# A change to a kernel

A Trainium2 kernel in Tile for eight cores. Each change is traced through the code before it is run; then its result is given, and at the end why.

## The inputs

From the reference program:

~~~python
kernel_name = 'mk_perceiver_d1_seqx_r8_101271'
~~~

The reference program's inputs, by name, type and shape, before any split over the cores:

~~~text
x: bfloat16 [2, 128, 256]
ctx_2048: bfloat16 [2, 2048, 256]
L0_xattn_Wq: bfloat16 [256, 256]
L0_xattn_Wk: bfloat16 [256, 256]
L0_xattn_Wv: bfloat16 [256, 256]
L0_attn_W_qkv: bfloat16 [256, 768]
L0_attn_b_qkv: bfloat16 [768]
L0_attn_W_out: bfloat16 [256, 256]
L0_attn_b_out: bfloat16 [256]
L0_ffn_gate_w: bfloat16 [64, 256]
L0_ffn_w_gate_up: bfloat16 [64, 352, 256]
L0_ffn_w_down: bfloat16 [64, 256, 176]
L0_ffn_ws_gate_up: bfloat16 [704, 256]
L0_ffn_ws_down: bfloat16 [256, 352]
~~~

## The kernel

This version passes the check below.

~~~python
import math
import concourse.bass as bass
from concourse import mybir
from concourse.bass import MemoryType
from concourse.masks import make_identity
from contextlib import ExitStack
BF = mybir.dt.bfloat16
F32 = mybir.dt.float32
ACT = mybir.ActivationFunctionType
ALU = mybir.AluOpType
AX = mybir.AxisListType
ET = mybir.EngineType
HG = ("core_b", "hbm")
ALL8 = ("core_a", "core_b", "hbm")
def input_shard_spec():
    return {
        "x": ("core_a", None, None),
        "ctx_2048": ("core_a", None, None),
        "L0_xattn_Wk": (HG, None),
        "L0_xattn_Wv": (HG, None),
        "L0_attn_W_qkv": (None, HG),
        "L0_attn_b_qkv": (HG,),
        "L0_ffn_w_gate_up": (ALL8, None, None),
        "L0_ffn_w_down": (ALL8, None, None),
    }
def bc(ap, axis, n):
    ap = ap.unsqueeze(axis)
    shape = list(ap.shape)
    shape[axis] = n
    return ap.to_broadcast(shape)
def kernel(tc, ins, outs):
    with ExitStack() as es:
        _kernel(tc, ins, outs, es)
def _kernel(tc, ins, outs, es):
    nc = tc.nc
    full = lambda h: h[tuple(slice(None) for _ in h.shape)]
    ins = {n: full(h) for n, h in ins.items()}
    out = full(outs[0])
    x_d, ctx_d = ins["x"], ins["ctx_2048"]
    groups = [list(range(8))]
    cst = es.enter_context(tc.tile_pool(name="cst", bufs=1))
    wrk = es.enter_context(tc.tile_pool(name="wrk", bufs=2))
    es.enter_context(tc.manual_schedule(engines={ET.PE, ET.Activation, ET.DVE, ET.SP, ET.Pool}))
    xs = cst.tile([128, 256], BF, name="xs")
    wkv = cst.tile([128, 2, 128], BF, name="wkv")
    wq = cst.tile([128, 2, 256], BF, name="wq")
    ctxT = cst.tile([128, 2, 2048], BF, name="ctxT")
    starts, chunks = [0, 2, 4, 8, 12], [2, 2, 4, 4, 4]
    def load_ctx(t, n):
        r = slice(t * 128, (t + n) * 128)
        nc.sync.dma_start_transpose(out=ctxT[:, :, r], in_=ctx_d[0, r, :])
    nc.scalar.dma_start(out=wq[:], in_=ins["L0_xattn_Wq"].rearrange("(o p) d -> p o d", p=128))
    nc.scalar.preload_act_table_set("natural_log_exp_and_others")
    nc.sync.dma_start(out=xs[:], in_=x_d[0])
    nc.sync.dma_start(out=wkv[:, 1, :], in_=ins["L0_xattn_Wv"].rearrange("r (h d) -> (r h) d", h=2))
    nc.gpsimd.dma_start(out=wkv[:, 0, :], in_=ins["L0_xattn_Wk"].rearrange("r (h d) -> (r h) d", h=2))
    load_ctx(0, 4)
    load_ctx(4, 4)
    load_ctx(8, 8)
    ps = es.enter_context(tc.tile_pool(name="ps", bufs=1, space=MemoryType.PSUM))
    cnt = [0, 0, 0]
    def bk(b, shape, dt=F32):
        cnt[0] += 1
        return ps.tile(shape, dt, name=f"b{b}_{cnt[0]}", offset=2048 * b, bufs=1)
    def ps_s():
        cnt[1] += 1
        return bk(2 * ((cnt[1] + 1) % 2), [128, 2, 512])
    def ps_tr(shape, dt=BF):
        cnt[2] += 1
        return bk(4 + cnt[2] % 2, shape, dt)
    def ps_pj(shape):
        return bk(6, shape)
    ones = cst.tile([128, 128], BF, name="ones")
    nc.vector.memset(ones[:], 1.0)
    eps5 = cst.tile([128, 1], F32, name="eps5")
    nc.vector.memset(eps5[:], 1e-5)
    eps6 = cst.tile([128, 1], F32, name="eps6")
    nc.vector.memset(eps6[:], 1e-6)
    qh = cst.tile([128, 544], BF, name="qh")
    nc.vector.memset(qh[:], 0.0)
    pid = nc.vector.partition_id()
    grp = pid % 4
    bat = pid // 4
    idf = cst.tile([128, 128], F32, name="idf")
    make_identity(nc, idf[:])
    idb = cst.tile([128, 128], BF, name="idb")
    acc = bk(7, [128, 2, 128])
    def warm(n):
        for _ in range(n):
            nc.tensor.matmul(
                acc[:, 0, :], lhsT=ones[:], rhs=ones[:], start=True, stop=True, skip_group_check=True
            )
    pid_pe = nc.tensor.partition_id()
    bat_pe = pid_pe // 4
    grp_pe = pid_pe % 4
    warm(14)
    wgu_d = ins["L0_ffn_w_gate_up"]
    guT = cst.tile([128, 2, 2, 1408], BF, name="guT")
    wd = cst.tile([128, 2, 8, 176], BF, name="wd")
    wqkv = cst.tile([128, 2, 192], BF, name="wqkv")
    wout = cst.tile([64, 4, 256], BF, name="wout")
    bout = cst.tile([128, 256], BF, name="bout")
    bqkv = cst.tile([128, 192], BF, name="bqkv")
    gw = cst.tile([64, 256], BF, name="gw")
    sguT = cst.tile([128, 2, 704], BF, name="sguT")
    sd = cst.tile([128, 2, 384], BF, name="sd")
    for j in range(2):
        for g in range(2):
            nc.sync.dma_start(
                out=wqkv[64 * g + 32 * j : 64 * g + 32 * j + 32],
                in_=ins["L0_attn_W_qkv"].rearrange("(j k g c) n -> j g c k n", j=2, k=2, g=2)[j, g],
            )
    dr = es.enter_context(tc.tile_pool(name="dr", bufs=1, space=MemoryType.DRAM))
    gun = cst.tile([128, 2, 2816], BF, name="gun")
    nc.sync.dma_start_transpose(out=gun[:], in_=wgu_d.rearrange("e f d -> (e f) d"))
    nc.sync.dma_start_transpose(out=sguT[:], in_=ins["L0_ffn_ws_gate_up"])
    nc.sync.dma_start(out=wout[:], in_=ins["L0_attn_W_out"].rearrange("(g p) n -> p g n", p=64))
    nc.sync.dma_start(out=bqkv[:], in_=ins["L0_attn_b_qkv"].partition_broadcast(128))
    nc.sync.dma_start(out=bout[:], in_=ins["L0_attn_b_out"].partition_broadcast(128))
    nc.sync.dma_start(out=gw[:], in_=ins["L0_ffn_gate_w"])
    for hh in range(2):
        nc.sync.dma_start(
            out=wd[:, hh], in_=ins["L0_ffn_w_down"][:, hh * 128 : (hh + 1) * 128, :].rearrange("e p f -> p e f")
        )
    wsd = ins["L0_ffn_ws_down"].rearrange("(k p) f -> p k f", p=128)
    nc.sync.dma_start(out=sd[:, :, 0:256], in_=wsd[:, :, 0:256])
    nc.sync.dma_start(out=sd[:, :, 288:384], in_=wsd[:, :, 256:352])
    guv = guT[:].rearrange("p k s (e j i) -> p k s i (e j)", e=8, j=16)
    vaug = cst.tile([128, 16, 8, 32], BF, name="vaug")
    for v in range(4):
        nc.gpsimd.memset(vaug[:, 4 * v : 4 * v + 4, :, 8:9], 1.0)
    nc.gpsimd.memset(sd[:, :, 256:288], 0.0)
    qz = cst.tile([128, 4, 512], BF, name="qz")
    nc.gpsimd.memset(qz[:], 0.0)
    vs = cst.tile([128, 4, 17], BF, name="vs")
    qk = cst.tile([128, 2, 4, 32], BF, name="qk")
    wc = cst.tile([128, 2, 192], BF, name="wc")
    st1 = wrk.tile([128, 6], F32, name="st1")
    mv1 = wrk.tile([128, 2], F32, name="mv1")
    nc.vector.bn_stats(st1[:], xs[:])
    nc.vector.bn_aggr(mv1[:], st1[:])
    nc.vector.tensor_copy(idb[:], idf[:])
    xc = wrk.tile([128, 256], BF, name="xc")
    nc.vector.tensor_scalar(xc[:], xs[:], mv1[:, 0:1], None, op0=ALU.subtract)
    epsq = wrk.tile([128, 1], F32, name="epsq")
    def cp(eng, o, i):
        nc.vector.tensor_copy(o, i) if eng == "v" else nc.scalar.copy(o, i)
    kT = cst.tile([128, 8, 128], BF, name="kT")
    U = [dict() for _ in range(5)]
    def stepB(u, pk, t0=0, t1=9):
        for t in range(t0, min(t1, chunks[u])):
            c = (starts[u] + t) * 128
            for k in range(2):
                nc.tensor.matmul(
                    pk[:, t, :], lhsT=ctxT[:, k, c : c + 128], rhs=wkvT[:, k, :], start=(k == 0), stop=(k == 1)
                )
        U[u]["pk"] = pk
    def kview(t, n, s):
        return t.rearrange("p n (h d s) -> p (n h) d s", h=8, s=2)[:, :, :, s]
    def stepB2(u):
        n = chunks[u]
        kv = wrk.tile([128, 4, 128], BF, name="kv")
        nc.vector.tensor_copy(kv[:, 0:n], U[u]["pk"][:, 0:n])
        U[u]["kv"] = kv
    def stepC(u):
        s, n = starts[u], chunks[u]
        kv = U[u]["kv"][:, 0:n]
        ksq = wrk.tile([128, 32, 8], F32, name="ksq")
        nc.gpsimd.tensor_tensor(ksq[:, 0 : 8 * n], kview(kv, n, 0), kview(kv, n, 0), op=ALU.mult)
        nc.gpsimd.tensor_copy(vaug[:, s : s + n, :, 0:8].rearrange("p n h d -> p (n h) d"), kview(kv, n, 1))
        U[u]["ksq"] = ksq
    def stepD(u):
        n = chunks[u]
        ssk = wrk.tile([128, 32], F32, name="ssk", bufs=5)
        nc.vector.tensor_reduce(ssk[:, 0 : 8 * n], U[u]["ksq"][:, 0 : 8 * n], axis=AX.X, op=ALU.add)
        U[u]["ssk"] = ssk
    def stepE(u):
        m = 8 * chunks[u]
        lnk = wrk.tile([128, 32], F32, name="lnk")
        nc.scalar.activation(lnk[:, 0:m], U[u]["ssk"][:, 0:m], ACT.Ln, bias=eps6[:], scale=0.125)
        rk = wrk.tile([128, 32], F32, name="rk", bufs=5)
        nc.scalar.activation(rk[:, 0:m], lnk[:, 0:m], ACT.Exp, scale=-0.5)
        U[u]["rk"] = rk
    def stepF(u, src):
        m = 8 * chunks[u]
        kh = wrk.tile([128, 32, 8], BF, name="kh", bufs=5)
        nc.vector.tensor_tensor(kh[:, 0:m], src, bc(U[u]["rk"][:, 0:m], 2, 8), op=ALU.mult)
        U[u]["kh"] = kh
    def stepG(u):
        s, n = starts[u], chunks[u]
        pkt = bk({1: 4, 2: 4, 3: 5, 4: 5}[u], [128, n // 2, 128], BF)
        khf = U[u]["kh"][:].rearrange("p a d -> p (a d)")
        for t in range(n // 2):
            nc.tensor.transpose(pkt[:, t, :], khf[:, t * 128 : (t + 1) * 128], idb[:])
        nc.vector.tensor_copy(kT[:, s // 2 : (s + n) // 2, :], pkt[:])
    def lnk(u):
        m = 8 * chunks[u]
        U[u]["lnk"] = wrk.tile([128, 32], F32, name="lnk")
        nc.scalar.activation(U[u]["lnk"][:, 0:m], U[u]["ssk"][:, 0:m], ACT.Ln, bias=eps6[:], scale=0.125)
    def rk(u):
        m = 8 * chunks[u]
        U[u]["rk"] = wrk.tile([128, 32], F32, name="rk", bufs=5)
        nc.scalar.activation(U[u]["rk"][:, 0:m], U[u]["lnk"][:, 0:m], ACT.Exp, scale=-0.5)
    wqT = cst.tile([128, 2, 2, 32], BF, name="wqT")
    pwq = bk(0, [128, 4, 32])
    for k in range(2):
        for o in range(2):
            nc.tensor.matmul(
                pwq[:, 2 * k + o, :], lhsT=wq[:, o, k * 128 : (k + 1) * 128], rhs=idb[:, bass.ds(grp_pe * 32, 32)],
                start=True, stop=True,
            )
    p = bk(4, [128, 2, 128], BF)
    for v in range(2):
        nc.tensor.transpose(p[:, v, :], wkv[:, v, :], idb[:])
    pxc = bk(1, [128, 2, 128], BF)
    for k in range(2):
        nc.tensor.transpose(pxc[:, k, :], xc[:, k * 128 : (k + 1) * 128], idb[:])
    warm(4)
    nc.vector.tensor_copy(wqT[:].rearrange("p k o c -> p (k o) c"), pwq[:])
    nc.vector.tensor_scalar(epsq[:], mv1[:, 1:2], 1e-5, 1e-6, op0=ALU.add, op1=ALU.mult)
    xcT = cst.tile([128, 2, 128], BF, name="xcT")
    nc.vector.tensor_copy(xcT[:], pxc[:])
    wkvT = cst.tile([128, 2, 128], BF, name="wkvT")
    nc.scalar.copy(wkvT[:].rearrange("p k (v r) -> p v r k", v=2), p[:].rearrange("p v (r k) -> p v r k", k=2))
    pq = bk(1, [128, 64])
    for k in range(2):
        nc.tensor.matmul(
            pq[:], lhsT=xcT[:, k, :], rhs=wqT[:, k].rearrange("p o c -> p (o c)"), start=(k == 0), stop=(k == 1)
        )
    sq = wrk.tile([128, 64], F32, name="sq")
    nc.scalar.activation(sq[:], pq[:], ACT.Square)
    ssq = wrk.tile([128, 8], F32, name="ssq")
    nc.vector.tensor_reduce(ssq[:], sq[:].rearrange("p (h d) -> p h d", d=8), axis=AX.X, op=ALU.add)
    rq = wrk.tile([128, 8], F32, name="rq")
    pk0 = bk(2, [128, 2, 128])
    stepB(0, pk0)
    pk1 = bk(6, [128, 2, 128])
    stepB(1, pk1)
    def ksqa(u, pk):
        ksq_ = wrk.tile([128, 32, 8], F32, name="ksq")
        m = 8 * chunks[u]
        nc.scalar.activation(ksq_[:, 0:m], kview(pk[:], chunks[u], 0), ACT.Square)
        U[u]["ksq"] = ksq_
    ksqa(0, pk0)
    lnq = wrk.tile([128, 8], F32, name="lnq")
    nc.scalar.activation(lnq[:], ssq[:], ACT.Ln, bias=epsq[:], scale=0.125)
    nc.scalar.activation(rq[:], lnq[:], ACT.Exp, scale=-0.5)
    ksqa(1, pk1)
    stepD(0)
    pk2 = bk(5, [128, 4, 128])
    stepB(2, pk2)
    lnk(0)
    for c in range(2):
        nc.vector.tensor_tensor(
            qh[:].rearrange("p (h x) -> p h x", x=136)[:, :, 64 * c : 64 * c + 64].rearrange(
                "p h (o y) -> p o h y", o=2
            )[:, :, :, 0:8],
            pq[:].rearrange("p (o h d) -> p o h d", o=2, d=8),
            bc(rq[:].rearrange("p (o h) -> p o h", o=2), 3, 8), op=ALU.mult,
        )
    pqT = [bk(0, [128, 2, 128], BF), bk(3, [128, 2, 128], BF)]
    for c in range(4):
        nc.tensor.transpose(pqT[c // 2][:, c % 2, :], qh[:, 128 * c : 128 * c + 128], idb[:])
    rk(0)
    ksqa(2, pk2)
    qbd = cst.tile([128, 4, 128], BF, name="qbd")
    qbdf = qbd[:].rearrange("p h q -> p (h q)")
    def kcopy(u):
        U[u]["kk"] = kk = wrk.tile([128, 32, 8], BF, name="kk")
        nc.vector.tensor_copy(kk[:], kview(U[u]["pk"][:], 4, 0))
    def ksqr(u):
        U[u]["ksq"] = ksq = wrk.tile([128, 32, 8], BF, name="ksqb")
        nc.vector.tensor_tensor(ksq[:], U[u]["kk"][:], U[u]["kk"][:], op=ALU.mult)
    def vcopy(u):
        s, n = starts[u], chunks[u]
        nc.vector.tensor_copy(
            vaug[:, s : s + n, :, 0:8].rearrange("p n h d -> p (n h) d"), kview(U[u]["pk"][:], n, 1)
        )
    stepD(1)
    stepF(0, kview(pk0[:], 2, 0))
    lnk(1)
    nc.scalar.copy(qbd[:, 2:4], pqT[1][:])
    nc.vector.tensor_copy(qbd[:, 0:2], pqT[0][:])
    stepD(2)
    rk(1)
    pkt0 = bk(1, [128, 128], BF)
    nc.tensor.transpose(pkt0[:], U[0]["kh"][:].rearrange("p a d -> p (a d)")[:, 0:128], idb[:])
    nc.vector.tensor_copy(kT[:, 0, :], pkt0[:])
    lnk(2)
    rk(2)
    stepF(1, kview(pk1[:], 2, 0))
    vcopy(0)
    vcopy(1)
    warm(4)
    sps, pts = {}, {}
    def S(t):
        sp = ps_s()
        for j in range(2):
            r = 64 * (t % 2) + 32 * j
            if t < 2:
                nc.tensor.matmul(
                    sp[:, j, :], lhsT=kT[r : r + 32, t // 2, :], rhs=qbdf[r : r + 32, :], start=True, stop=True,
                    tile_position=(r, 0),
                )
            else:
                nc.tensor.matmul(sp[:, j, :], lhsT=kT[:, t // 2, :], rhs=qz[:, r // 32, :], start=True, stop=True)
        sps[t] = sp
    def E(t):
        pt = wrk.tile([128, 2, 4, 128], BF, name="p", bufs=4)
        nc.scalar.activation(pt[:].rearrange("p j h q -> p j (h q)"), sps[t][:], ACT.Exp, scale=float(8 ** -0.5))
        pts[t] = pt
    pv = acc[:, 0, 0:72].rearrange("p (j h d) -> p j h d", j=2, h=4)
    def PV(t):
        for j in range(2):
            for h in range(4):
                nc.tensor.matmul(
                    pv[:, j, h, :], lhsT=pts[t][:, j, h, :], rhs=vaug[:, t, 4 * j + h, 0:9],
                    start=(t == 0 and j == 0 and h == 0), stop=(t == 15), skip_group_check=True,
                )
    wdf = wd[:].rearrange("p h e f -> p h (e f)")
    wdT = cst.tile([128, 11, 256], BF, name="wdT")
    wsdT = cst.tile([128, 3, 256], BF, name="wsdT")
    gwT = cst.tile([128, 2, 64], BF, name="gwT")
    def trS(bank):
        p = bk(bank, [128, 3, 2, 128], BF)
        for c in range(3):
            for k in range(2):
                nc.tensor.transpose(p[:, c, k, :], sd[:, k, 128 * c : 128 * c + 128], idb[:])
        nc.scalar.copy(wsdT[:].rearrange("p c (k h) -> p c k h", k=2), p[:])
    def trG(bank):
        p = bk(bank, [128, 2, 64], BF)
        for k in range(2):
            nc.tensor.transpose(p[:, k, :], gw[:, k * 128 : (k + 1) * 128], idb[0:64, 0:64])
        nc.scalar.copy(gwT[:], p[:])
    x1 = cst.tile([128, 8, 64], BF, name="x1")
    def stepBh(u, h):
        if "pk" not in U[u]:
            U[u]["pk"] = bk({3: 6, 4: 4}[u], [128, 4, 128])
        stepB(u, U[u]["pk"], h, h + 1)
    def stepV(u, eng):
        s, n = starts[u], chunks[u]
        eng.tensor_copy(
            vaug[:, s : s + n, :, 0:8].rearrange("p n h d -> p (n h) d"), kview(U[u]["kv"][:, 0:n], n, 1)
        )
    def stepC2(u):
        n = chunks[u]
        ksq = wrk.tile([128, 32, 8], BF, name="ksqb")
        k_ = kview(U[u]["kv"][:, 0:n], n, 0)
        nc.vector.tensor_tensor(ksq[:, 0 : 8 * n], k_, k_, op=ALU.mult)
        U[u]["ksq"] = ksq
        stepV(u, nc.gpsimd)
    S(0)
    stepG(1)
    S(1)
    stepF(2, kview(pk2[:], 4, 0))
    for h in range(4):
        stepBh(3, h)
    stepG(2)
    for v in range(4):
        nc.gpsimd.tensor_copy(qz[32 * v : 32 * v + 32, v, :], qbdf[32 * v : 32 * v + 32, :])
    nc.gpsimd.memset(vs[:], 1.0)
    nc.gpsimd.memset(qk[:], 0.0)
    I32 = mybir.dt.int32
    def newton(u, eng):
        m = 8 * chunks[u]
        a = wrk.tile([128, 32], F32, name="nwa")
        eng.tensor_scalar(a[:, 0:m], U[u]["ssk"][:, 0:m], 0.125, 1e-6, op0=ALU.mult, op1=ALU.add)
        y = wrk.tile([128, 32], F32, name="rk", bufs=5)
        eng.tensor_scalar(
            y[:, 0:m].bitcast(I32), a[:, 0:m].bitcast(I32), -0.5, float(0x5F3759DF), op0=ALU.mult, op1=ALU.add
        )
        yield
        t = wrk.tile([128, 32], F32, name="nwt")
        for _ in range(2):
            eng.tensor_tensor(t[:, 0:m], y[:, 0:m], y[:, 0:m], op=ALU.mult)
            yield
            if eng is nc.vector:
                eng.scalar_tensor_tensor(t[:, 0:m], t[:, 0:m], -0.5, a[:, 0:m], op0=ALU.mult, op1=ALU.mult)
                yield
                eng.scalar_tensor_tensor(y[:, 0:m], t[:, 0:m], 1.5, y[:, 0:m], op0=ALU.add, op1=ALU.mult)
            else:
                eng.tensor_tensor(t[:, 0:m], t[:, 0:m], a[:, 0:m], op=ALU.mult)
                eng.tensor_scalar(t[:, 0:m], t[:, 0:m], -0.5, 1.5, op0=ALU.mult, op1=ALU.add)
                eng.tensor_tensor(y[:, 0:m], t[:, 0:m], y[:, 0:m], op=ALU.mult)
            yield
        U[u]["rk"] = y
    def run(g):
        for _ in g:
            pass
    def newton_v(u, v=None):
        for n, _ in enumerate(newton(u, nc.vector)):
            if n == 2 and v is not None:
                v()
    def compact(k, s):
        nc.vector.tensor_copy(
            guT[:, k, s].rearrange("p (e f) -> p e f", e=8),
            gun[:, k].rearrange("p (e s f) -> p s e f", e=8, s=2)[:, s],
        )
    pre = {
        5: lambda: stepG(3),
        9: lambda: stepG(4),
    }
    mid = {}
    post = {
        0: lambda: (kcopy(3), ksqr(3), stepD(3), vcopy(2), stepBh(4, 0)),
        1: lambda: (newton_v(3), stepF(3, U[3]["kk"][:]), stepBh(4, 1), norm_products(
            [(U[u]["ssk"], U[u]["rk"], 8 * chunks[u]) for u in range(4)] + [(ssq, rq, 8)], 0)),
        2: lambda: stepBh(4, 2),
        3: lambda: stepBh(4, 3),
        4: lambda: (kcopy(4), ksqr(4), stepD(4)),
        5: lambda: (newton_v(4, lambda: vcopy(3)), stepF(4, U[4]["kk"][:]), vcopy(4)),
        10: lambda: compact(0, 0),
        11: lambda: (compact(0, 1), compact(1, 0), weights(), consts()),
        12: lambda: center(),
        13: lambda: compact(1, 1),
    }
    z = cst.tile([128, 136], F32, name="z")
    def norm_products(terms, c):
        for s_, r_, m in terms:
            nc.gpsimd.tensor_tensor(z[:, c : c + m], s_[:, 0:m], r_[:, 0:m], op=ALU.mult)
            nc.gpsimd.tensor_tensor(z[:, c : c + m], z[:, c : c + m], r_[:, 0:m], op=ALU.mult)
            c += m
    def norm_check():
        zr = wrk.tile([128, 1], F32, name="zr")
        nc.vector.tensor_reduce(zr[:], z[:], axis=AX.X, op=ALU.max)
        zm = wrk.tile([1, 1], F32, name="zm")
        nc.gpsimd.tensor_reduce(zm[:], zr[:], axis=AX.C, op=ALU.max)
        bad = wrk.tile([1, 1], mybir.dt.int32, name="bad")
        nc.gpsimd.tensor_scalar(bad[:], zm[:, 0:1], 16.0, None, op0=ALU.is_gt)
        return nc.values_load(bad[:], engines=[ET.Pool], min_val=0, max_val=1)
    xown = cst.tile([128, 2, 32], BF, name="xown")
    selx = cst.tile([128, 16], BF, name="selx")
    def center():
        pw = bk(6, [128, 192])
        for k in range(2):
            nc.tensor.matmul(pw[:], lhsT=ones[:], rhs=wp[:, k].rearrange("p s c -> p (s c)"), start=(k == 0), stop=(k == 1))
        nc.vector.scalar_tensor_tensor(
            wc[:], bc(pw[:], 1, 2), -1.0 / 256, wp[:].rearrange("p k s c -> p k (s c)"), op0=ALU.mult, op1=ALU.add
        )
    def weights():
        for s in range(3):
            for k in range(2):
                nc.vector.tensor_scalar(
                    wp[:, k, s].rearrange("p (h d) -> p h d", h=4),
                    wqkv[:, k].rearrange("p (h c) -> p h c", h=4)[:, :, 16 * s : 16 * s + 16],
                    1.0 if s else 0.25, None, op0=ALU.mult,
                )
    def consts():
        for s in range(3):
            nc.vector.tensor_scalar(
                bq[:, s].rearrange("p (h d) -> p h d", h=4),
                bqkv[:].rearrange("p (h c) -> p h c", h=4)[:, :, 16 * s : 16 * s + 16],
                1.0 if s else 0.25, None, op0=ALU.mult,
            )
        nc.vector.tensor_copy(selx[:], idb[:, bass.ds(pid * 16, 16)])
        nc.vector.tensor_copy(xown[:], xs[:].rearrange("p (j c) -> p j c", j=2)[:, :, bass.ds(grp * 32, 32)])
        with nc.allow_low_precision(reason="0/1 mask"):
            nc.vector.tensor_reduce(selr[:], idf[:].rearrange("p (r a) -> p a r", r=8), axis=AX.X, op=ALU.add)
    wp = cst.tile([128, 2, 3, 64], BF, name="wp")
    bq = cst.tile([128, 3, 64], BF, name="bq")
    selr = cst.tile([128, 16], BF, name="selr")
    for t in range(16):
        E(t)
        if t == 12:
            unsafe = norm_check()
        if t in pre:
            pre[t]()
        if t + 2 < 16:
            S(t + 2)
        if t in mid:
            mid[t]()
        PV(t)
        if t in post:
            post[t]()
        if t == 10:
            cc1_ctx = tc.collective(replica_groups=groups, shared_outs=[x1[:]], sems=1)
            cc1 = cc1_ctx.__enter__()
            norm_products([(U[4]["ssk"], U[4]["rk"], 32)], 104)
    def max_attention():
        g = nc.gpsimd
        qd = dr.tile([64, 128], BF, name="qd")
        md = dr.tile([8, 16, 128], F32, name="md")
        me = dr.tile([8, 128], F32, name="me")
        nd = dr.tile([8, 9, 128], F32, name="nd")
        for o in range(2):
            for h in range(4):
                r = 32 * o + 8 * h
                g.dma_start(out=qd[r : r + 8, :], in_=qbd[r : r + 8, h, :])
        qB = cst.tile([128, 64, 128], BF, name="qB")
        g.dma_start(out=qB[:].rearrange("p c q -> p (c q)"), in_=qd[:].flatten().partition_broadcast(128))
        kall = cst.tile([128, 16, 8, 8], BF, name="kall")
        for u in range(5):
            s, n = starts[u], chunks[u]
            g.tensor_copy(kall[:, s : s + n], U[u]["kh"][:, 0 : 8 * n].rearrange("p (t h) d -> p t h d", h=8))
        base = cst.tile([128, 1], F32, name="base")
        g.memset(base[:], math.exp(8 ** -0.5))
        pr = cst.tile([128, 5, 16, 128], F32, name="pr")
        m1 = cst.tile([1, 128], F32, name="m1")
        mb = cst.tile([128, 128], F32, name="mb")
        n1 = cst.tile([1, 9, 128], F32, name="n1")
        sc, m16 = pr[:, 4], pr[0:16, 0]
        for h in range(8):
            for e in range(2):
                g.tensor_tensor(
                    pr[:, 0:4], bc(kall[:, :, h, 4 * e : 4 * e + 4].rearrange("p t d -> p d t"), 3, 128),
                    bc(qB[:, 8 * h + 4 * e : 8 * h + 4 * e + 4, :], 2, 16), op=ALU.mult,
                )
                g.tensor_tensor(pr[:, 0:2], pr[:, 0:2], pr[:, 2:4], op=ALU.add)
                if e:
                    g.tensor_tensor(sc, sc, pr[:, 0], op=ALU.add)
                    g.tensor_tensor(sc, sc, pr[:, 1], op=ALU.add)
                else:
                    g.tensor_tensor(sc, pr[:, 0], pr[:, 1], op=ALU.add)
            g.tensor_reduce(m16[0:1], sc, axis=AX.C, op=ALU.max)
            g.dma_start(out=md[h : h + 1], in_=m16[0:1])
            g.dma_start(out=m16[:, 0, :], in_=md[h])
            g.tensor_reduce(m1[:], m16[:, 0, :], axis=AX.C, op=ALU.max)
            g.dma_start(out=me[h : h + 1, :], in_=m1[:])
            g.dma_start(out=mb[:], in_=me[h, :].partition_broadcast(128))
            g.tensor_tensor(sc, sc, bc(mb[:], 1, 16), op=ALU.subtract)
            scf = sc.rearrange("p t q -> p (t q)")
            g.tensor_tensor(scf, base[:].to_broadcast([128, 2048]), scf, op=ALU.pow)
            for e in range(2):
                g.tensor_tensor(
                    pr[:, 0:4], bc(vaug[:, :, h, 4 * e : 4 * e + 4].rearrange("p t d -> p d t"), 3, 128),
                    bc(sc, 1, 4), op=ALU.mult,
                )
                w = 4 + e
                for n in (8, 4, 2, 1):
                    g.tensor_tensor(pr[:, 0:w, 0:n], pr[:, 0:w, 0:n], pr[:, 0:w, n : 2 * n], op=ALU.add)
                g.tensor_reduce(n1[:, 4 * e : 4 * e + w], pr[:, 0:w, 0], axis=AX.C, op=ALU.add)
            g.dma_start(out=nd[h : h + 1], in_=n1[:])
        num = cst.tile([128, 8, 9], F32, name="num")
        g.dma_start(out=num[:], in_=nd[:].rearrange("h d q -> q h d"))
        neg = cst.tile([128, 1], F32, name="neg")
        g.memset(neg[:], -1.0)
        g.tensor_tensor(num[:, :, 8], num[:, :, 8], neg[:].to_broadcast([128, 8]), op=ALU.pow)
        g.tensor_tensor(num[:, :, 0:8], num[:, :, 0:8], bc(num[:, :, 8], 2, 8), op=ALU.mult)
        g.tensor_tensor(
            mine[:].rearrange("p j (h d) -> p j h d", d=8), num[:, :, 0:8].rearrange("p (j h) d -> p j h d", j=2),
            xown[:].rearrange("p j (h d) -> p j h d", d=8), op=ALU.add,
        )
    def warmb(b, n):
        t = bk(b, [128, 128])
        for _ in range(n):
            nc.tensor.matmul(t[:], lhsT=ones[:], rhs=ones[:], start=True, stop=True)
    rden = wrk.tile([128, 2, 4], F32, name="rden")
    nc.vector.reciprocal(rden[:], pv[:, :, :, 8])
    o1 = wrk.tile([128, 2, 4, 8], F32, name="o1")
    nc.vector.tensor_tensor(
        o1[:].rearrange("p j h d -> p (j h) d"), pv[:, :, :, 0:8].rearrange("p j h d -> p (j h) d"),
        bc(rden[:].rearrange("p j h -> p (j h)"), 2, 8), op=ALU.mult,
    )
    mine = wrk.tile([128, 2, 32], BF, name="mine")
    nc.vector.tensor_tensor(
        mine[:], o1[:].rearrange("p j h d -> p j (h d)"),
        xown[:], op=ALU.add,
    )
    with tc.If(unsafe != 0):
        max_attention()
    (recv,) = cc1.sems
    inc = cc1.remote_dma_broadcast_einops(
        x1[:], mine[:].rearrange("p j c -> p (j c)"), remote_sem=recv, repeat="R p f -> S p R f"
    )
    cc1.wait_inc(recv, inc, acquire=[x1[:]])
    cc1_ctx.__exit__(None, None, None)
    banks = [4, 5, 6, 0, 1, 2, 3, 4, 5]
    def trans(blk, n, bank, eng):
        p = bk(bank, [128, n, 2, 128], BF)
        for a in range(n):
            for k in range(2):
                nc.tensor.transpose(p[:, a, k, :], blk(a, k), idb[:])
        return p
    def late_wd(i0, n, bank, eng):
        p = trans(lambda a, k: wdf[:, k, i0 + a :: 11], n, bank, eng)
        cp(eng, wdT[:, i0 : i0 + n, :].rearrange("p i (k h) -> p i k h", k=2), p[:])
    trS(4)
    late_wd(0, 3, 5, "v")
    trG(6)
    warmb(7, 6)
    warmb(7, 5)
    at = cst.tile([64, 8, 128], BF, name="at")
    cc2_ctx = tc.collective(replica_groups=groups, shared_outs=[at[:]], sems=1)
    cc2 = cc2_ctx.__enter__()
    def rstd_of(var, name):
        ln = wrk.tile([128, 1], F32, name="ln_" + name)
        nc.scalar.activation(ln[:], var, ACT.Ln, bias=eps5[:])
        r = wrk.tile([128, 1], F32, name="r_" + name)
        nc.scalar.activation(r[:], ln[:], ACT.Exp, scale=-0.5)
        return r
    x1o = x1[:, bass.ds(bat * 4, 4), :]
    p = bk(6, [128, 2, 128], BF)
    for k in range(2):
        nc.tensor.transpose(p[:, k, :], x1[:, bass.ds(bat_pe * 4 + 2 * k, 2), :].rearrange("p g c -> p (g c)"), idb[:])
    st2 = wrk.tile([128, 6], F32, name="st2")
    nc.vector.bn_stats(st2[:], x1o.rearrange("p g c -> p (g c)"))
    mv2 = wrk.tile([128, 2], F32, name="mv2")
    x1T = wrk.tile([128, 2, 128], BF, name="x1T")
    nc.scalar.copy(x1T[:], p[:])
    nc.vector.bn_aggr(mv2[:], st2[:])
    r2 = rstd_of(mv2[:, 1:2], "2")
    warmb(7, 5)
    pp = bk(4, [128, 192])
    for k in range(2):
        nc.tensor.matmul(pp[:], lhsT=x1T[:, k, :], rhs=wc[:, k, :], start=(k == 0), stop=(k == 1))
    nc.vector.scalar_tensor_tensor(
        qk[:].rearrange("p s h c -> p (s h) c")[:, :, 0:16], pp[:, 0:128].rearrange("p (h d) -> p h d", d=16), r2[:],
        bq[:, 0:2].rearrange("p s (h d) -> p (s h) d", d=16), op0=ALU.mult, op1=ALU.add,
    )
    warmb(7, 12)
    qkT = wrk.tile([128, 2, 128], BF, name="qkT")
    for s in range(2):
        pt_ = bk(5 + s, [128, 128], BF)
        nc.tensor.transpose(pt_[:], qk[:, s].rearrange("p h c -> p (h c)"), idb[:])
        cp("vs"[s], qkT[:, s, :], pt_[:])
    warmb(7, 7)
    qsT, ksT = qkT[:, 0, :], qkT[:, 1, :]
    nc.vector.scalar_tensor_tensor(
        vs[:, :, 0:16], pp[:, 128:192].rearrange("p (h d) -> p h d", d=16), r2[:],
        bq[:, 2].rearrange("p (h d) -> p h d", d=16), op0=ALU.mult, op1=ALU.add,
    )
    sc2 = []
    negm = wrk.tile([128, 4], F32, name="negm")
    pn = wrk.tile([128, 4, 128], BF, name="pn")
    pt = wrk.tile([128, 4, 128], BF, name="pt")
    for h in range(4):
        s = bk(h, [128, 128])
        sc2.append(s)
        r = 32 * h
        nc.tensor.matmul(s[:], lhsT=qsT[r : r + 16, :], rhs=ksT[r : r + 16, :], start=True, stop=True, tile_position=(r, 0))
    for h in range(4):
        src = sc2[h][:]
        nc.vector.tensor_reduce(negm[:, h : h + 1], src, axis=AX.X, op=ALU.max, negate=True)
        nc.scalar.activation(pn[:, h], src, ACT.Exp, bias=negm[:, h : h + 1])
    warmb(7, 8)
    px = []
    def px_init(b):
        px.append(bk(2 + b, [128, 256]))
        nc.tensor.matmul(
            px[b][:], lhsT=idb[:], rhs=x1[:, 4 * b : 4 * b + 4, :].rearrange("p g (j c) -> p j g c", j=2),
            start=True, stop=False,
        )
        nc.tensor.matmul(px[b][:], lhsT=idb[:], rhs=bout[:], start=False, stop=False)
    for h in range(4):
        pp_ = bk(4 + h % 3, [128, 128], BF)
        nc.tensor.transpose(pp_[:], pn[:, h], idb[:])
        nc.vector.tensor_copy(pt[:, h], pp_[:])
    px_init(0)
    pa = bk(0, [128, 4, 17])
    for h in range(4):
        nc.tensor.matmul(pa[:, h, :], lhsT=pt[:, h, :], rhs=vs[:, h, :], start=True, stop=True)
    px_init(1)
    warmb(1, 7)
    rs = wrk.tile([128, 4], F32, name="rs")
    nc.vector.reciprocal(rs[:], pa[:, :, 16])
    ao = wrk.tile([128, 4, 16], BF, name="ao")
    nc.vector.tensor_tensor(ao[:], pa[:, :, 0:16], bc(rs[:], 2, 16), op=ALU.mult)
    pao = bk(6, [64, 128], BF)
    nc.tensor.transpose(pao[:], ao[:].rearrange("p h d -> p (h d)"), idb[:])
    mine2 = wrk.tile([64, 128], BF, name="mine2")
    nc.vector.tensor_copy(mine2[:], pao[:])
    (recv,) = cc2.sems
    inc = cc2.remote_dma_broadcast_einops(at[:], mine2[:], remote_sem=recv, repeat="R p f -> S p R f")
    cc2.wait_inc(recv, inc, acquire=[at[:]])
    cc2_ctx.__exit__(None, None, None)
    late_wd(3, 4, 5, "s")
    late_wd(7, 4, 6, "v")
    warmb(7, 4)
    rv = cst.tile([128, 512], BF, name="rv")
    cc3_ctx = tc.collective(replica_groups=groups, shared_outs=[rv[:]], sems=1)
    cc3 = cc3_ctx.__enter__()
    for b in range(2):
        for g in range(4):
            nc.tensor.matmul(px[b][:], lhsT=at[:, 4 * b + g, :], rhs=wout[:, g, :], start=False, stop=(g == 3))
    xT = cst.tile([128, 2, 256], BF, name="xT")
    mv3 = cst.tile([128, 2, 2], F32, name="mv3")
    xn3 = cst.tile([128, 2, 256], BF, name="xn3")
    r3 = []
    for b in range(2):
        st3 = wrk.tile([128, 6], F32, name="st3")
        nc.vector.bn_stats(st3[:], px[b][:])
        nc.vector.bn_aggr(mv3[:, b, :], st3[:])
        r3.append(rstd_of(mv3[:, b, 1:2], "3"))
    nc.scalar.preload_act_table_set("silu_and_others")
    for b in range(2):
        nc.vector.tensor_scalar(
            xn3[:, b, :], px[b][:], mv3[:, b, 0:1], r3[b][:], op0=ALU.subtract, op1=ALU.mult
        )
    x2 = cst.tile([128, 2, 256], F32, name="x2")
    for b in range(2):
        nc.scalar.copy(x2[:, b, :], px[b][:])
    b0, b1 = bk(0, [128, 512]), bk(1, [128, 512])
    pl = [b0[:, 0:64], b1[:, 0:64]]
    warmb(5, 18)
    for b in range(2):
        pxt = bk(6 + b, [128, 2, 128], BF)
        for k in range(2):
            nc.tensor.transpose(pxt[:, k, :], xn3[:, b, k * 128 : (k + 1) * 128], idb[:])
        nc.vector.tensor_copy(xT[:, :, b * 128 : (b + 1) * 128], pxt[:])
        if b == 0:
            warmb(5, 3)
    def PL(b):
        for k in range(2):
            nc.tensor.matmul(
                pl[b], lhsT=xT[:, k, b * 128 : (b + 1) * 128], rhs=gwT[:, k, :], start=(k == 0), stop=(k == 1)
            )
    top = wrk.tile([128, 2, 8], F32, name="top")
    ntop = wrk.tile([128, 2], F32, name="ntop")
    th = wrk.tile([128, 2, 64], F32, name="th")
    ex = wrk.tile([128, 2, 64], F32, name="ex")
    s64 = wrk.tile([128, 2], F32, name="s64")
    s6 = wrk.tile([128, 2], F32, name="s6")
    w = wrk.tile([128, 2, 64], F32, name="w")
    hall = cst.tile([128, 11, 256], BF, name="hall")
    gus, sgs = {}, {}
    pairs = [[0, 1], [2, 3], [4, 5], [6, 7], [8, 9], [10]]
    def GU(n, bs=slice(0, 256), gs=(0, 1)):
        if n not in gus:
            gus[n] = bk([4, 6, 2][n % 3], [128, 2, 2, 256])
        for g in gs:
            for a, i in enumerate(pairs[n]):
                for k in range(2):
                    nc.tensor.matmul(
                        gus[n][:, g, a, bs], lhsT=guv[:, k, g, i], rhs=xT[:, k, bs], start=(k == 0), stop=(k == 1)
                    )
    def SI(n):
        sgs[n] = wrk.tile([128, 2, 256], BF, name="sg", bufs=3)
        m = len(pairs[n])
        nc.scalar.activation(sgs[n][:, 0:m], gus[n][:, 0, 0:m], ACT.Silu)
    us = {}
    def CU(n):
        us[n] = wrk.tile([128, 2, 256], BF, name="u", bufs=3)
        m = len(pairs[n])
        nc.scalar.copy(us[n][:, 0:m], gus[n][:, 1, 0:m])
    def UC(n):
        i, m = pairs[n][0], len(pairs[n])
        nc.gpsimd.tensor_tensor(us[n][:, 0:m], us[n][:, 0:m], bc(comb[:], 1, m), op=ALU.mult)
    pc = b1[:, 64:192].bitcast(BF).rearrange("p (b t) -> p b t", b=2)
    so = b0[:, 64:256].rearrange("p (g c t) -> p g c t", g=2, c=3)
    def SH():
        for g in range(2):
            for c in range(3):
                f = 352 * g + [0, 128, 224][c]
                for k in range(2):
                    nc.tensor.matmul(
                        so[:, g, c, :], lhsT=sguT[:, k, f : f + 128], rhs=xo[:, k].rearrange("p b t -> p (b t)"),
                        start=(k == 0), stop=(k == 1),
                    )
    def HU(n):
        i, m = pairs[n][0], len(pairs[n])
        nc.vector.tensor_tensor(hall[:, i : i + m, :], sgs[n][:, 0:m], us[n][:, 0:m], op=ALU.mult)
    def HC(n):
        i, m = pairs[n][0], len(pairs[n])
        nc.vector.tensor_tensor(hall[:, i : i + m, :], hall[:, i : i + m, :], bc(comb[:], 1, m), op=ALU.mult)
    x2s = cst.tile([128, 2, 2, 256], BF, name="x2s")
    nc.gpsimd.tensor_copy(x2s[:, 0], x2[:])
    nc.gpsimd.tensor_tensor(x2s[:, 1], x2[:], x2s[:, 0], op=ALU.subtract)
    PL(0)
    GU(0, slice(0, 128))
    PL(1)
    GU(0, slice(128, 256))
    xo = wrk.tile([128, 2, 2, 16], BF, name="xo")
    for b in range(2):
        nc.vector.max(top[:, b, :], pl[b])
        nc.vector.tensor_scalar(ntop[:, b : b + 1], top[:, b, 0:1], -0.5, None, op0=ALU.mult)
        nc.scalar.activation(th[:, b, :], pl[b], ACT.Tanh, bias=ntop[:, b : b + 1], scale=0.5)
    nc.vector.tensor_copy(xo[:], xT[:].rearrange("p k (b t) -> p k b t", b=2)[:, :, :, bass.ds(pid * 16, 16)])
    ys_ = []
    def DN(n):
        for i, b in [(i, b) for i in pairs[n] for b in range(2)] if n < 5 else [(i, b) for b in range(2) for i in pairs[n]]:
                nc.tensor.matmul(
                    ys_[b][:], lhsT=hall[:, i, b * 128 : (b + 1) * 128], rhs=wdT[:, i, :],
                    start=(i == 0), stop=(i == 10),
                )
    own = bass.ds(pid * 8, 8)
    no = wrk.tile([128, 2, 8], F32, name="no")
    nc.vector.tensor_scalar(no[:], th[:, :, own], -1.0, 1.0, op0=ALU.mult, op1=ALU.add)
    nc.vector.reciprocal(no[:], no[:])
    eo = wrk.tile([128, 2, 8], F32, name="eo")
    nc.vector.scalar_tensor_tensor(eo[:], th[:, :, own], 1.0, no[:], op0=ALU.add, op1=ALU.mult)
    cmb = wrk.tile([128, 2, 8, 16], BF, name="cmb")
    for b in range(2):
        nc.vector.scalar_tensor_tensor(
            cmb[:, b], bc(pl[b][:, own], 2, 16), top[:, b, 5:6], bc(eo[:, b], 2, 16), op0=ALU.is_ge, op1=ALU.mult
        )
    comb = cst.tile([128, 256], BF, name="comb")
    nth = wrk.tile([128, 2, 64], F32, name="nth")
    den = wrk.tile([128, 2], F32, name="den")
    rd = wrk.tile([128, 2], F32, name="rd")
    def divisor():
        nc.vector.tensor_scalar(nth[:], th[:], -1.0, 1.0, op0=ALU.mult, op1=ALU.add)
        yield
        for b in range(2):
            nc.vector.reciprocal(nth[:, b], nth[:, b])
            yield
        for b in range(2):
            nc.vector.scalar_tensor_tensor(
                ex[:, b, :], th[:, b, :], 1.0, nth[:, b, :], op0=ALU.add, op1=ALU.mult, accum_out=s64[:, b : b + 1]
            )
        yield
        for b in range(2):
            nc.vector.scalar_tensor_tensor(
                w[:, b, :], pl[b], top[:, b, 5:6], ex[:, b, :], op0=ALU.is_ge, op1=ALU.mult,
                accum_out=s6[:, b : b + 1],
            )
            yield
        nc.vector.scalar_tensor_tensor(den[:], s64[:], 1e-20, s6[:], op0=ALU.mult, op1=ALU.add)
        nc.vector.reciprocal(rd[:], den[:])
        yield
    div = divisor()
    for n in range(6):
        if n:
            GU(n)
        SI(n)
        CU(n)
        if n == 2:
            for b in range(2):
                nc.tensor.transpose(pc[:, b, :], cmb[:, b].rearrange("p e j -> p (e j)"), idb[:])
            HU(0)
            nc.vector.tensor_copy(comb[:], pc.rearrange("p b t -> p (b t)"))
            HC(0)
            UC(2)
            HU(1)
            next(div)
            HC(1)
            next(div)
            next(div)
            HU(2)
            next(div)
        if n == 3:
            UC(3)
        if n == 4:
            HU(4)
            HU(3)
            HC(4)
        if n == 5:
            HU(5)
            next(div)
            HC(5)
            next(div)
            next(div)
    ys_ += [bk(4, [128, 256]), bk(5, [128, 256])]
    for n in range(6):
        DN(n)
    SH()
    ys = wrk.tile([128, 2, 256], BF, name="ys")
    nc.vector.tensor_scalar(ys[:, 0], ys_[0][:], rd[:, 0:1], None, op0=ALU.mult)
    nc.scalar.activation(ys[:, 1], ys_[1][:], ACT.Copy, scale=rd[:, 1:2])
    ssg = wrk.tile([128, 3, 32], BF, name="ssg")
    nc.scalar.activation(ssg[:], so[:, 0], ACT.Silu)
    hs = wrk.tile([128, 3, 32], BF, name="hs")
    nc.vector.tensor_tensor(hs[:], ssg[:], so[:, 1], op=ALU.mult)
    (recv,) = cc3.sems
    inc = cc3.remote_dma_broadcast_einops(
        rv[:], ys[:].rearrange("p b h -> p (b h)"), remote_sem=recv, rearrange="R (S a) c -> S (R a) c", sizes={"a": 16}
    )
    cc3.wait_inc(recv, inc, acquire=[rv[:]])
    cc3_ctx.__exit__(None, None, None)
    fin = cst.tile([128, 512], BF, name="fin")
    cc4_ctx = tc.collective(replica_groups=groups, shared_outs=[fin[:]], sems=1)
    cc4 = cc4_ctx.__enter__()
    pr = [bk(6, [16, 256]), bk(7, [16, 256])]
    for b in range(2):
        for v in range(2):
            nc.tensor.matmul(pr[b][:], lhsT=selx[:], rhs=x2s[:, v, b, :], start=(v == 0), stop=False)
    for b in range(2):
        for c in range(3):
            nc.tensor.matmul(
                pr[b][:], lhsT=hs[:, c, 16 * b : 16 * b + 16], rhs=wsdT[:, c, :], start=False, stop=False
            )
    rsum = wrk.tile([16, 512], BF, name="rsum")
    for b in range(2):
        nc.tensor.matmul(pr[b][:], lhsT=selr[:], rhs=rv[:, 256 * b : 256 * b + 256], start=False, stop=True)
        cp("vs"[b], rsum[:, 256 * b : 256 * b + 256], pr[b][:])
    (recv,) = cc4.sems
    inc = cc4.remote_dma_broadcast_einops(fin[:], rsum[:], remote_sem=recv, repeat="R a c -> S (R a) c")
    cc4.wait_inc(recv, inc, acquire=[fin[:]])
    cc4_ctx.__exit__(None, None, None)
    nc.sync.dma_start(out=out.rearrange("b p h -> p b h"), in_=fin[:].rearrange("p (b h) -> p b h", b=2))
~~~

## The check

Each version is built for the chip and then run in the instruction-level simulator with its race detector on. The run must end, and the outputs must be finite and agree with the reference within bounds. A version can fail by a data race, a semaphore race, a deadlock, NaN or inf, wrong values, a read of memory that it has not written, or a refusal by the build. The simulator fills memory that was never written with NaN and refuses most reads of bytes that still belong to an earlier tile. Tile gives a tile its slot at its first write; tiles of one tag take their slots in the order in which the code first writes them, while other ready work may be reordered; a deadlock over slots is found when the kernel is built. The race detector takes semaphore waits and drains, with what follows from them, as order. Queue order serves between TensorE's matmuls and transposes, except in the row-tile case below; on another engine it does not order a compute instruction's write after an earlier compute instruction's read, whatever the distance. It also counts as data races, when nothing orders them, two engines on one PSUM bank and 32-partition quadrant, reads included; two matmuls from different row tiles of one tiling mode into one bank and quadrant; and two Pool instructions in which different Q7 cores both read or both write the same 16 partitions, the cores being counted from each operand's start partition. A wait on an engine's compute instruction covers its earlier compute instructions. Most reads of SBUF or PSUM bytes last written under another tensor's name are refused, padding included.

## Change 1, to the kernel above

~~~diff
--- before.py
+++ after.py
@@ -281,16 +281,12 @@
     lnk(1)
     nc.scalar.copy(qbd[:, 2:4], pqT[1][:])
     nc.vector.tensor_copy(qbd[:, 0:2], pqT[0][:])
-    stepD(2)
     rk(1)
     pkt0 = bk(1, [128, 128], BF)
     nc.tensor.transpose(pkt0[:], U[0]["kh"][:].rearrange("p a d -> p (a d)")[:, 0:128], idb[:])
     nc.vector.tensor_copy(kT[:, 0, :], pkt0[:])
-    lnk(2)
-    rk(2)
+    stepD(2)
     stepF(1, kview(pk1[:], 2, 0))
-    vcopy(0)
-    vcopy(1)
     warm(4)
     sps, pts = {}, {}
     def S(t):
@@ -349,17 +345,6 @@
         nc.vector.tensor_tensor(ksq[:, 0 : 8 * n], k_, k_, op=ALU.mult)
         U[u]["ksq"] = ksq
         stepV(u, nc.gpsimd)
-    S(0)
-    stepG(1)
-    S(1)
-    stepF(2, kview(pk2[:], 4, 0))
-    for h in range(4):
-        stepBh(3, h)
-    stepG(2)
-    for v in range(4):
-        nc.gpsimd.tensor_copy(qz[32 * v : 32 * v + 32, v, :], qbdf[32 * v : 32 * v + 32, :])
-    nc.gpsimd.memset(vs[:], 1.0)
-    nc.gpsimd.memset(qk[:], 0.0)
     I32 = mybir.dt.int32
     def newton(u, eng):
         m = 8 * chunks[u]
@@ -384,13 +369,23 @@
                 eng.tensor_tensor(y[:, 0:m], t[:, 0:m], y[:, 0:m], op=ALU.mult)
             yield
         U[u]["rk"] = y
+    def newton_v(u, fill):
+        for n, _ in enumerate(newton(u, nc.vector)):
+            if n in fill:
+                fill[n]()
+    S(0)
+    newton_v(2, {0: lambda: vcopy(0), 2: lambda: stepG(1), 4: lambda: vcopy(1)})
+    S(1)
+    stepF(2, kview(pk2[:], 4, 0))
+    for h in range(4):
+        stepBh(3, h)
+    for v in range(4):
+        nc.gpsimd.tensor_copy(qz[32 * v : 32 * v + 32, v, :], qbdf[32 * v : 32 * v + 32, :])
+    nc.gpsimd.memset(vs[:], 1.0)
+    nc.gpsimd.memset(qk[:], 0.0)
     def run(g):
         for _ in g:
             pass
-    def newton_v(u, v=None):
-        for n, _ in enumerate(newton(u, nc.vector)):
-            if n == 2 and v is not None:
-                v()
     def compact(k, s):
         nc.vector.tensor_copy(
             guT[:, k, s].rearrange("p (e f) -> p e f", e=8),
@@ -402,13 +397,14 @@
     }
     mid = {}
     post = {
-        0: lambda: (kcopy(3), ksqr(3), stepD(3), vcopy(2), stepBh(4, 0)),
-        1: lambda: (newton_v(3), stepF(3, U[3]["kk"][:]), stepBh(4, 1), norm_products(
+        0: lambda: (kcopy(3),),
+        1: lambda: (stepG(2), ksqr(3), stepD(3), newton_v(3, {2: lambda: vcopy(2)}),
+            stepF(3, U[3]["kk"][:]), norm_products(
             [(U[u]["ssk"], U[u]["rk"], 8 * chunks[u]) for u in range(4)] + [(ssq, rq, 8)], 0)),
-        2: lambda: stepBh(4, 2),
-        3: lambda: stepBh(4, 3),
+        2: lambda: (stepBh(4, 0), stepBh(4, 1)),
+        3: lambda: (stepBh(4, 2), stepBh(4, 3)),
         4: lambda: (kcopy(4), ksqr(4), stepD(4)),
-        5: lambda: (newton_v(4, lambda: vcopy(3)), stepF(4, U[4]["kk"][:]), vcopy(4)),
+        5: lambda: (newton_v(4, {2: lambda: vcopy(3)}), stepF(4, U[4]["kk"][:]), vcopy(4)),
         10: lambda: compact(0, 0),
         11: lambda: (compact(0, 1), compact(1, 0), weights(), consts()),
         12: lambda: center(),
~~~

### Trace

1. The hunks, in order.
 - Hunk 1: `stepD(2)` (tag `ssk`) moves below the `kT[:, 0, :]` copy. `lnk(2)`, `rk(2)`, `vcopy(0)` and `vcopy(1)` leave this place. Touched: pk0 in bank 2, pk1 in bank 6.
 - Hunk 2: the block `S(0)`, `stepG(1)`, `S(1)`, `stepF(2)`, four `stepBh(3, h)`, `stepG(2)` and the Pool instructions is removed here.
 - Hunk 3: `newton_v(u, fill)` takes a dict. The block returns with `newton_v(2, {0: vcopy(0), 2: stepG(1), 4: vcopy(1)})` between `S(0)` and `S(1)`, and without `stepG(2)`. The old `newton_v` goes. Tags `nwa`, `nwt` (two slots) and `rk` (five) are used.
 - Hunk 4: `stepG(2)`, `ksqr(3)`, `stepD(3)` and `vcopy(2)` go to `post[1]`. The `stepBh(4, ...)` calls go to `post[2]` and `post[3]`. `post[5]` passes a dict. Banks 4, 5 and 6.

2. Do the fill indices fire? `newton` yields once after writing `y`, and then on the Vector path three times per pass of a two-pass loop: after `t=y*y`, after the product with `a`, and after the update of `y`. That gives n = 0 to 6. Keys 0, 2 and 4 all occur. The `for` exhausts the generator, so `U[u]["rk"] = y` runs before `stepF(2, ...)` reads `U[2]["rk"]`. All three call sites pass a dict. `I32`, `vcopy` and `stepG` are bound before the call.

3. Who writes the operands of `newton(2)`? `stepD(2)` writes `U[2]["ssk"][:, 0:32]`, because `chunks[2]` is 4 and m = 32. Its source is the `ksq` tile written by `ksqa(2, pk2)`, all 32×8 values. `a`, `y` and `t` are written over 0:32 before they are read, and `stepF(2)` reads `rk` over 0:32. No unwritten column is read. All operands are SBUF tiles starting at partition 0, so the two-quadrant hazard of the Vector engine does not arise.

4. Do the slots of the tags close a cycle?
 - `rk`: rk(0), rk(1), then y for u = 2, 3, 4, which is five writes in five slots, as before.
 - `ssk` and `kh` also have five each.
 - `nwa` and `nwt` now have three tiles in two slots. The tiles for u = 4, in `post[5]`, take the slots of u = 2, whose last reader is the final update of `y` ahead of `S(1)`, on the same Vector queue. The wait points backwards.
 - `ksq` has three tiles in two slots. `ksqa(2)` needs `stepD(0)`, which is still emitted before it. Delaying `stepD(2)` holds only the last tile, and no later `ksq` is written.
 - `lnk` loses one write.

5. Does moving `vcopy(0)` past `S(0)` let scores overwrite pk0? `ps_s` gives 2*((1+1)%2) = 0 for the first call, so `S(0)` fills banks 0 and 1. The second gives 2*((2+1)%2) = 2, so `S(1)` fills banks 2 and 3. pk0 is in bank 2, and its last read is `vcopy(0)` at n = 0, emitted before `S(1)`. In banks 0 and 1, pqT[0] was read by `qbd[:, 0:2]`, pq by the `qh` products and pkt0 by the `kT[:, 0, :]` copy, all earlier. Bank 3 held pqT[1], read by the scalar copy into `qbd[:, 2:4]`. The lifetimes are disjoint in code order.

6. Is pk1 still alive at n = 4? Bank 6 is next claimed by `bk({3: 6, 4: 4}[u], ...)` in `stepBh(3, 0)`, which comes after the whole `newton_v(2, ...)`. pk1's readers are `ksqa(1)`, `stepF(1)` and `vcopy(1)`, all emitted before it. TensorE waits there for the Vector copy, and that copy waits for nothing later on TensorE.

7. Can `stepG(1)` inside the Vector sequence hang? Its transposes need `kh` of u = 1 from `stepF(1)`, which is emitted before `warm(4)`. On TensorE they sit behind `S(0)`, which needs `kT[:, 0, :]` and `qbd`, both emitted earlier. The copy into `kT[:, 1:2, :]` then waits for those transposes. No edge leads from `S(0)` or the transposes to a Vector instruction after that copy. The wait graph is acyclic at this point.

8. Is kT ready for each score? `S(0)` and `S(1)` read `kT[:, 0, :]`. `S(2)` at t=0 and `S(3)` at t=1 read `kT[:, 1, :]` from `stepG(1)`. `S(4)` at t=2 reads `kT[:, 2, :]`, and `stepG(2)` writes 2:4 in `post[1]`, one trip earlier. `S(7)` at t=5 still reads index 3. `S(8)` at t=6 reads index 4, written by `stepG(3)` at `pre[5]`. The `qz` copies, read first by `S(2)`, are emitted before the loop.

9. Is vaug ready for each PV? `PV(0)` and `PV(1)` read tiles 0 and 1, from `vcopy(0)`. `PV(2)` and `PV(3)` read tiles 2 and 3, from `vcopy(1)`. `PV(4)` at t=4 reads tiles that `vcopy(2)` writes in `post[1]`. `PV(8)` follows `vcopy(3)` in `post[5]`. Column 8 keeps its Pool memset, which touches other bytes.

10. Bank 4's uses have moved in time: does `stepG(2)` meet pk4? The sequence is pkt of u=1, pkt of u=2 in `post[1]`, then pk4 first written by `stepBh(4, 0)` in `post[2]`. Had `stepBh(4, 0)` stayed in `post[0]`, `stepG(2)` would have waited for bank 4 while pk4 held it, and pk4's release needs work written after `stepG(2)`, a deadlock over slots; hunk 4 moves it too. Tiles 0 and 1 of u=4 are made at t=2, tiles 2 and 3 at t=3, and `kcopy(4)` reads all four at t=4. Bank 5 holds pk2 until `vcopy(2)` in `post[1]`, and `stepG(3)` takes it at t=5. Bank 6 holds pk3 from before the loop through `vcopy(3)` in `post[5]`, and `center()` claims it at t=12.

11. Can two engines meet in a bank unordered? The language's dependency tracking serializes two engines within one PSUM tensor, and each handover in steps 5, 6 and 10 waits on the old tile's accessors. Scalar and Vector reads of pk1 or pk2 fall under that tracking. The row-tile matmuls of `S(0)` write banks 0 and 1 separately, those of `S(1)` banks 2 and 3, and the inserted transposes write bank 4. Different row tiles therefore do not share a bank.

12. The loop's waits. At t=1, TensorE runs `S(3)` (after `E(1)` frees banks 2 and 3), `PV(1)`, then the transposes of `stepG(2)`, whose `kh` came from `stepF(2)` before the loop. The Vector copy to kT waits for them, then `ksqr(3)`, `stepD(3)` and `newton_v(3)` run. `E(2)` needs `S(2)` from t=0. TensorE meets `S(4)`, waiting on the kT copy, whose inputs are all earlier on TensorE. No cycle appears here either.

13. Values and the fallback. The exponent path for u=2 is replaced by two Newton passes from the magic start. The start carries about 3% error at most; two passes square it to about 1e-3 and then to a few parts per million, below bf16 rounding. `norm_products` for u in 0..3 runs after `newton_v(3)` and fills columns 16+16+32+32 = 96, plus 8 for q, giving 104, which matches the constant 104 used for u=4. Products stay near or below 8, so the bound of 16.0 does not select the fallback. Pool reads `rk` and `ssk` tiles that are never recycled.

14. The Pool sequence keeps its order: four `qz` copies, then the `vs` and `qk` memsets, then the products. Only its place relative to other engines moved.

15. Weighing: no fault was reached. The riskiest new access is `vcopy(1)`, reading bank 6 in the middle of the Newton sequence; it closes because `stepBh(3, h)` is written after `newton_v(2, ...)`. Next is `stepG(2)` in bank 4, closed by the move of `stepBh(4, 0)` to `post[2]`. The forecast is a pass, with a small remainder for schedule details that are not printed.

Verdict before the run: it passes the check (chance of passing: 90 in 100).

### Result

The version passed the check.

## Why change 1 passed

A near version deadlocked:

~~~text
concourse.bass_interp.DeadlockException: Deadlock detected!
Tile b6_15_317 (needed by I-318, InstMatmult from kernel.py::154) is waiting for a slot of tag 'offset=12288 bytes=2048 bufs=1 align_bytes=32' of pool 'ps' (bufs=1); all of that tag's slots are held by b6_7_231.
If the tiles on a line above must be live at the same time, raise bufs= for their tag or give some of them another tag.
If tiles on the same bytes must be live at the same time, give one of them other bytes, for example with offset= or a larger ring window.
Core 0, ins I-319, InstMatmult from kernel.py::154 deadlocked waiting for instruction I-318, InstMatmult from kernel.py::154 to start in instruction I-319
[cut]
~~~

From that version to this one:

~~~diff
--- before.py
+++ after.py
@@ -375,5 +375,5 @@
                 fill[n]()
     S(0)
-    newton_v(2, {0: lambda: vcopy(0), 2: lambda: stepG(1)})
+    newton_v(2, {0: lambda: vcopy(0), 2: lambda: stepG(1), 4: lambda: vcopy(1)})
     S(1)
     stepF(2, kview(pk2[:], 4, 0))
@@ -399,5 +399,5 @@
     post = {
         0: lambda: (kcopy(3),),
-        1: lambda: (stepG(2), vcopy(1), ksqr(3), stepD(3), newton_v(3, {2: lambda: vcopy(2)}),
+        1: lambda: (stepG(2), ksqr(3), stepD(3), newton_v(3, {2: lambda: vcopy(2)}),
             stepF(3, U[3]["kk"][:]), norm_products(
             [(U[u]["ssk"], U[u]["rk"], 8 * chunks[u]) for u in range(4)] + [(ssq, rq, 8)], 0)),
~~~

The easiest place to break was bank 6. `pk1 = bk(6, [128, 2, 128])` holds that bank until its last reader, `vcopy(1)`. The next tile there is pk3, made by `bk({3: 6, 4: 4}[u], [128, 4, 128])` inside `stepBh(3, 0)`. Each bank has `bufs=1`, so the first matmul of `stepBh(3, 0)` must wait for every access to pk1 that the code makes.

In this version `4: lambda: vcopy(1)` runs within `newton_v(2, ...)`, ahead of the four `stepBh(3, h)`. Its source pk1 and its destination `vaug` depend on nothing later, so the bank is freed.

The near version put `vcopy(1)` in `post[1]`, after `stepBh(3, h)`, after `kcopy(3)` in `post[0]`, and after `stepG(2)`, whose transposes are written behind those matmuls. Its message fits: `b6_15_317`, needed by a matmult, waits for a slot "held by b6_7_231". Counting `bk` calls, the seventh is pk1 and the fifteenth is pk3. The matmuls of pk3 waited for pk1's release, and the copy that would release it stood, in the order of the code, behind work that needed pk3: `kcopy(3)`, also a Vector instruction, reads pk3 and is written before it.

That the bank has one slot comes from the code's `bufs=1` and the message; that the slot is released only after all accessors of its tile is the language's rule.

On a chip. No chip run of this version is shown, and a pass in the simulator leaves that open.

The trace in hindsight. The forecast was right. Step 6 decided it: pk1's readers are "all emitted before" `stepBh(3, 0)`, the point on which the near version failed. Step 10 rightly covers the matching move in bank 4.

Step 13 says "Pool reads `rk` and `ssk` tiles that are never recycled". That holds for the five-slot tags. The same `norm_products` call also reads `ssq` and `rq`, which the step does not name; each is the only tile of its tag, so it is not recycled either.

Step 13's error bound rests on general knowledge of the magic start, not on a printed line; the pass settles that the values stay within the check. The pass also settles the doubts about cycles in steps 4, 7 and 12.

To carry over. When a reader of a one-slot PSUM tile is moved later under `manual_schedule`, check that on its own engine it does not stand behind the first write of the next tile on that bank, or behind anything that waits on that write.
